# A change to a kernel

A Trainium2 kernel in Tile for eight cores. Each change is traced through the code before it is run; then its result is given, and at the end why.

## The inputs

From the reference program:

~~~python
kernel_name = 'mk_seq_postln_d1_jaxref_r8_8682ca'
_drawn_inputs = setup_float32
def setup_float32(seed: int=0):
    np.random.seed(seed)
    _w = jnp.asarray
    def _L0_attn_setup():
        import jax, jax.numpy as jnp
        import numpy as np
        import math
        B, T, E = (1, 256, 128)
        H = 16
        D = E // H
        L = 64
        key = jax.random.key(0)
        ks = jax.random.split(key, 7)
        s = lambda fan: 1.0 / math.sqrt(fan)
        return {'hidden_states': jax.random.normal(ks[0], (B, T, E), dtype=jnp.float32), 'Wq': jax.random.normal(ks[1], (E, E), dtype=jnp.float32) * s(E), 'Wk_down': jax.random.normal(ks[2], (L, E), dtype=jnp.float32) * s(E), 'Wv_down': jax.random.normal(ks[3], (L, E), dtype=jnp.float32) * s(E), 'q_to_latent': jax.random.normal(ks[4], (H, D, L), dtype=jnp.float32) * s(D), 'v_up': jax.random.normal(ks[5], (H, L, D), dtype=jnp.float32) * s(L), 'Wout': jax.random.normal(ks[6], (E, E), dtype=jnp.float32) * s(E)}
    _L0_attn_in = _L0_attn_setup()
    def _L0_ffn_setup():
        import jax, jax.numpy as jnp
        import numpy as np
        B, S, D = (4, 256, 128)
        E, H, TOP_K = (8, 256, 2)
        key = jax.random.key(0)
        k_x, k_g, k_w1, k_w2, k_w3 = jax.random.split(key, 5)
        s_d = 1.0 / np.sqrt(D)
        s_h = 1.0 / np.sqrt(H)
        return {'x': jax.random.normal(k_x, (B, S, D), dtype=jnp.float32), 'w_gate': jax.random.normal(k_g, (D, E), dtype=jnp.float32) * s_d, 'w1': jax.random.normal(k_w1, (E, D, H), dtype=jnp.float32) * s_d, 'w3': jax.random.normal(k_w3, (E, D, H), dtype=jnp.float32) * s_d, 'w2': jax.random.normal(k_w2, (E, H, D), dtype=jnp.float32) * s_h}
    _L0_ffn_in = _L0_ffn_setup()
    _d = {'L0_attn_hidden_states': _L0_attn_in['hidden_states'], 'L0_attn_Wq': _L0_attn_in['Wq'], 'L0_attn_Wk_down': _L0_attn_in['Wk_down'], 'L0_attn_Wv_down': _L0_attn_in['Wv_down'], 'L0_attn_q_to_latent': _L0_attn_in['q_to_latent'], 'L0_attn_v_up': _L0_attn_in['v_up'], 'L0_attn_Wout': _L0_attn_in['Wout'], 'L0_ffn_w_gate': _L0_ffn_in['w_gate'], 'L0_ffn_w1': _L0_ffn_in['w1'], 'L0_ffn_w3': _L0_ffn_in['w3'], 'L0_ffn_w2': _L0_ffn_in['w2']}
    _x0 = _d['L0_attn_hidden_states']
    _d['L0_attn_hidden_states'] = jax.random.normal(jax.random.fold_in(jax.random.key(0), 1), (16, 512, 128), dtype=_x0.dtype)
    del _x0
    return _d
def setup_float32(seed=0):
    import zlib
    import numpy as np
    out = dict(_drawn_inputs(seed))
    spreads = {}
    factors = {}
    for name, (base, spread) in spreads.items():
        noise = np.random.default_rng([zlib.crc32(name.encode()), seed]).standard_normal(out[name].shape)
        drawn = base * np.exp(spread * noise) if base else spread * noise
        out[name] = jnp.asarray(drawn.astype(out[name].dtype))
    for name, factor in factors.items():
        out[name] = (out[name] * factor).astype(out[name].dtype)
    return out
def setup_inputs():
    return {k: jnp.asarray(v).astype(jnp.bfloat16) for k, v in setup_float32(0).items()}
~~~

## The kernel

This version passes the check below.

~~~python
import concourse.bass as bass
import concourse.tile as tile
from concourse import mybir
BF = mybir.dt.bfloat16
F32 = mybir.dt.float32
ACT = mybir.ActivationFunctionType
ALU = mybir.AluOpType
GROUPS = [list(range(8))]
NB = 2
T = 512
H = 16
NE = 8
def input_shard_spec():
    return {"L0_attn_hidden_states": (("core_a", "core_b", "hbm"), None, None)}
def kernel(tc, ins, outs):
    nc = tc.nc
    hs = ins["L0_attn_hidden_states"]
    out = outs[0]
    with (
        tc.sbuf_pool(name="const", bufs=1) as cp,
        tc.sbuf_pool(name="work", bufs=3) as wp,
        tc.psum_pool(name="acc", bufs=1) as ap,
    ):
        warm = cp.tile([128, 512], BF, name="warm")
        nc.vector.memset(warm[:], 0.0)
        wact = cp.tile([128, 1], F32, name="wact")
        nc.scalar.activation(wact[:], warm[:, 0:1], ACT.Exp)
        identb = cp.tile([128, 128], BF, name="identb")
        nc.gpsimd.memset(identb[:], 1.0)
        nc.gpsimd.affine_select(identb[:], identb[:], pattern=[[-1, 128]], compare_op=ALU.is_equal, fill=0.0, base=0, channel_multiplier=1)
        q2l = cp.tile([128, 64], BF, name="q2l")
        nc.sync.dma_start(out=q2l[:], in_=ins["L0_attn_q_to_latent"].rearrange("h d l -> (h d) l"))
        x = [cp.tile([128, 4, 128], BF, name=f"x{b}") for b in range(NB)]
        nc.sync.dma_start(out=x[0][:].rearrange("p (f j) e -> p f j e", f=2), in_=hs[0].rearrange("(f p j) e -> p f j e", f=2, j=2))
        wkd = cp.tile([64, 128], BF, name="wkd")
        nc.sync.dma_start(out=wkd[:], in_=ins["L0_attn_Wk_down"][:, :])
        wq = cp.tile([128, 128], BF, name="wq")
        nc.sync.dma_start(out=wq[:], in_=ins["L0_attn_Wq"][:, :])
        wvd = cp.tile([64, 128], BF, name="wvd")
        nc.sync.dma_start(out=wvd[:], in_=ins["L0_attn_Wv_down"][:, :])
        vup = cp.tile([64, 16, 8], BF, name="vup")
        nc.sync.dma_start(out=vup[:], in_=ins["L0_attn_v_up"].rearrange("h l d -> l h d"))
        nc.sync.dma_start(out=x[1][:].rearrange("p (f j) e -> p f j e", f=2), in_=hs[1].rearrange("(f p j) e -> p f j e", f=2, j=2))
        wout = cp.tile([128, 128], BF, name="wout")
        nc.sync.dma_start(out=wout[:], in_=ins["L0_attn_Wout"][:, :])
        wgb = cp.tile([128, 8], BF, name="wgb")
        nc.sync.dma_start(out=wgb[:], in_=ins["L0_ffn_w_gate"][:, :])
        w1 = cp.tile([128, NE, 256], BF, name="w1")
        nc.sync.dma_start(out=w1[:], in_=ins["L0_ffn_w1"].rearrange("e d h -> d e h"))
        w3 = cp.tile([128, NE, 256], BF, name="w3")
        nc.sync.dma_start(out=w3[:], in_=ins["L0_ffn_w3"].rearrange("e d h -> d e h"))
        w2 = cp.tile([128, NE, 2, 128], BF, name="w2")
        nc.sync.dma_start(out=w2[:], in_=ins["L0_ffn_w2"].rearrange("e (c p) d -> p e c d", p=128))
        hm = cp.tile([128, 16], F32, name="hm")
        nc.gpsimd.memset(hm[:], 1.0)
        nc.gpsimd.affine_select(hm[:], hm[:], pattern=[[-8, 16]], compare_op=ALU.is_ge, fill=0.0, base=0, channel_multiplier=1)
        nc.gpsimd.affine_select(hm[:], hm[:], pattern=[[8, 16]], compare_op=ALU.is_ge, fill=0.0, base=7, channel_multiplier=-1)
        tri = cp.tile([128, 64], BF, name="tri")
        nc.gpsimd.memset(tri[:], 1.0)
        for o in (0, 64):
            nc.gpsimd.affine_select(tri[o : o + 64, :], tri[o : o + 64, :], pattern=[[1, 64]], compare_op=ALU.is_ge, fill=0.0, base=0, channel_multiplier=-1)
        vd = [cp.tile([128, 8, 8, 18], BF, name=f"vd{b}") for b in range(NB)]
        pz = [cp.tile([128, 2, 2, 2, 64], BF, name=f"pz{i}") for i in range(6)]
        xd = [cp.tile([128, 8, 2, 64], BF, name=f"xd{b}") for b in range(NB)]
        def fill_v(b):
            nc.gpsimd.memset(vd[b][:], 0.0)
            nc.gpsimd.memset(vd[b][0:64, :, :, 8:9], 1.0)
            nc.gpsimd.memset(vd[b][64:128, :, :, 17:18], 1.0)
        for t in pz:
            nc.gpsimd.memset(t[:, :, :, 0, :], 0.0)
        fill_v(0)
        km = [cp.tile([128, 8, 8, 2, 64], BF, name=f"km{b}") for b in range(NB)]
        wvT = cp.tile([128, 128], BF, name="wvT")
        wkT = cp.tile([128, 128], BF, name="wkT")
        wqT = cp.tile([128, 128], BF, name="wqT")
        woutT = cp.tile([128, 128], BF, name="woutT")
        wg = cp.tile([128, 8], F32, name="wg")
        q2lT = cp.tile([64, 128], BF, name="q2lT")
        xT = [cp.tile([128, T], BF, name=f"xT{b}") for b in range(NB)]
        qT = [cp.tile([128, T], BF, name=f"qT{b}") for b in range(NB)]
        kT = [cp.tile([128, T], BF, name=f"kT{b}") for b in range(NB)]
        pvt = [cp.tile([128, 4, 128], BF, name=f"pvt{b}") for b in range(NB)]
        x1 = [cp.tile([128, 4, 128], F32, name=f"x1{b}") for b in range(NB)]
        x1T = [cp.tile([128, T], BF, name=f"x1T{b}") for b in range(NB)]
        xg = [cp.tile([128, NE, T], BF, name=f"xg{b}") for b in range(NB)]
        gTs = [[cp.tile([128, 256], BF, name=f"gT{b}{f}") for f in range(2)] for b in range(NB)]
        sel = cp.tile([128, 4, 128], BF, name="sel")
        neghalf = cp.tile([128, 2], F32, name="neghalf")
        identf = cp.tile([128, 128], F32, name="identf")
        iota8 = cp.tile([128, 8], F32, name="iota8")
        pools = {}
        def bank(tag="misc"):
            return ap.tile([128, 512], F32, name=tag)
        def big():
            return pools["big"].tile([128, 1024], F32, name="big")
        def tpose(dst, src, copy, ps):
            r, c = src.shape[0], src.shape[1]
            psb = ps[:].bitcast(BF)
            nc.tensor.transpose(psb[0:c, 0:r], src, identb[0:r, 0:r])
            copy(dst, psb[0:c, 0:r])
        def transpose_x(b, ps):
            psb = ps[:].bitcast(BF)
            for n in range(4):
                nc.tensor.transpose(psb[:, n * 128 : (n + 1) * 128], x[b][:, n, :], identb[:])
            return xT[b][:].rearrange("c (f p j) -> c f p j", f=2, j=2), psb[:, 0:512].rearrange("c (f j p) -> c f p j", f=2, j=2)
        def dup_x(b):
            nc.gpsimd.tensor_copy(xd[b][:], xT[b][:].rearrange("p (m s) -> p m s", m=8).unsqueeze(2).to_broadcast([128, 8, 2, 64]))
        def v_mm(b, half, tag):
            ps = bank(tag)
            for m in range(4):
                nc.tensor.matmul(ps[:, m * 128 : (m + 1) * 128], lhsT=xd[b][:, half * 4 + m, :, :].rearrange("p a s -> p (a s)"), rhs=wvT[:], start=True, stop=True)
            return ps[:].rearrange("p (m q a d) -> p m q a d", m=4, q=8, a=2)
        def v_evac(b, half, src):
            m = slice(half * 4, half * 4 + 4)
            nc.vector.tensor_copy(vd[b][0:64, m, :, 0:8], src[0:64, :, :, 0, :])
            nc.vector.tensor_copy(vd[b][64:128, m, :, 9:17], src[64:128, :, :, 1, :])
        def mask_k(b, q):
            for k in range(2):
                nc.vector.tensor_scalar(km[b][:, q, :, k, :], kT[b][:].rearrange("p (m s) -> p m s", m=8), hm[:, 2 * q + k : 2 * q + k + 1], None, op0=ALU.mult)
        def score(dst, b, q, m, t0, t1):
            nc.tensor.matmul(dst, lhsT=km[b][:, q, m, :, :].rearrange("p k s -> p (k s)"), rhs=qT[b][:, t0:t1], start=True, stop=True)
        def mask(dst, src):
            shape = list(src.shape)
            m = tri[:].unsqueeze(1)
            if len(shape) == 4:
                m = m.unsqueeze(1)
            nc.vector.tensor_tensor(dst, src, m.to_broadcast(shape), op=ALU.mult)
        slot = [0]
        normed = set()
        pvq = []
        late = []
        zn = [0]
        class Part:
            def __init__(self, b, f):
                self.b, self.f, self.acc = b, f, None
            def mm(self, n, q, m, l):
                first = self.acc is None
                if first:
                    self.acc = bank("pv")
                o = self.acc[:, n * 144 + q * 18 : n * 144 + q * 18 + 18]
                nc.tensor.matmul(o, lhsT=l, rhs=vd[self.b][:, m, q, :], start=first, stop=True, skip_group_check=True)
            def normalise(self):
                rs = wp.tile([128, 2, 16], F32, name="rs")
                a4 = self.acc[:, 0:288].rearrange("p (n h d) -> p n h d", n=2, h=16)
                nc.vector.reciprocal(rs[:], a4[:, :, :, 8])
                for n in range(2):
                    nc.vector.tensor_tensor(
                        pvt[self.b][:, 2 * self.f + n, :].rearrange("p (h d) -> p h d", h=16),
                        a4[:, n, :, 0:8],
                        rs[:, n, :].unsqueeze(2).to_broadcast([128, 16, 8]),
                        op=ALU.mult,
                    )
                normed.add((self.b, self.f))
            def zz(self):
                zn[0] += 1
                return pz[zn[0] % 6]
            def pairs01(self, q):
                b, t = self.b, big()
                for i in range(2):
                    score(t[:, i * 256 : i * 256 + 256], b, q + i, 0, 0, 256)
                for i in range(2):
                    o = 512 + i * 256
                    score(t[:, o : o + 192], b, q + i, 1, 64, 256)
                    score(t[:, o + 192 : o + 256], b, q + i, 3, 192, 256)
                a, z = self.expo(t), self.zz()
                def masks():
                    d = a[:, 0:512].rearrange("p (i c s) -> p i c s", i=2, s=64)[:, :, 0, :]
                    mask(d, d)
                    mask(z[:, :, :, 1, :], a[:, 512:1024].rearrange("p (i c s) -> p i c s", i=2, s=64)[:, :, 0:4:3, :])
                l = []
                for i in range(2):
                    o = 512 + i * 256
                    l.append((0, q + i, 0, a[:, i * 256 : i * 256 + 128]))
                    l.append((1, q + i, 0, a[:, i * 256 + 128 : i * 256 + 256]))
                    l.append((0, q + i, 1, self.flat(z, i, 0)))
                    l.append((1, q + i, 1, a[:, o + 64 : o + 192]))
                    l.append((1, q + i, 3, self.flat(z, i, 1)))
                self.after(masks, l)
            def rest0(self):
                self.rest(2, 1, 128)
            def rest1(self):
                self.rest(6, 1, 384)
            def rest(self, m, n, t0):
                b, t = self.b, big()
                for q in range(8):
                    score(t[:, q * 128 : q * 128 + 128], b, q, m, t0, t0 + 128)
                a = self.expo(t)
                def masks():
                    d = a[:].rearrange("p (q c s) -> p q c s", q=8, s=64)[:, :, 0, :]
                    mask(d, d)
                self.after(masks, [(n, q, m, a[:, q * 128 : q * 128 + 128]) for q in range(8)])
            def below1(self, q):
                b, t = self.b, big()
                for m in range(4):
                    score(t[:, m * 256 : m * 256 + 256], b, q, m, 256, 512)
                a = self.expo(t)
                self.after(lambda: None, [(n, q, m, a[:, m * 256 + n * 128 : m * 256 + n * 128 + 128]) for n in range(2) for m in range(4)])
            def pairs1(self, q):
                b, t = self.b, big()
                for i in range(2):
                    o = i * 512
                    score(t[:, o : o + 256], b, q + i, 4, 256, 512)
                    score(t[:, o + 256 : o + 448], b, q + i, 5, 320, 512)
                    score(t[:, o + 448 : o + 512], b, q + i, 7, 448, 512)
                a, z = self.expo(t), self.zz()
                def masks():
                    v = a[:].rearrange("p (i c s) -> p i c s", i=2, s=64)
                    mask(v[:, :, 0, :], v[:, :, 0, :])
                    mask(z[:, :, :, 1, :], v[:, :, 4:8:3, :])
                l = []
                for i in range(2):
                    o = i * 512
                    l.append((0, q + i, 4, a[:, o : o + 128]))
                    l.append((1, q + i, 4, a[:, o + 128 : o + 256]))
                    l.append((0, q + i, 5, self.flat(z, i, 0)))
                    l.append((1, q + i, 5, a[:, o + 320 : o + 448]))
                    l.append((1, q + i, 7, self.flat(z, i, 1)))
                self.after(masks, l)
            def flat(self, z, i, k):
                return z[:, i, k, :, :].rearrange("p a s -> p (a s)")
            def expo(self, t):
                a = wp.tile([128, 1024], BF, name="a", bufs=10)
                last_exp[0] = nc.scalar.activation(a[:], t[:], ACT.Exp, scale=0.125)
                return a
            def after(self, masks, l):
                late.append(masks)
                ready = max(slot[0] + 4, 6)
                for x in l:
                    pvq.append((ready, "mm", lambda x=x: self.mm(*x)))
                end_slot()
            def last(self):
                ready = pvq[-1][0]
                pvq.append((ready, "norm", self.normalise))
                pvq.append((ready, "gap", lambda: None))
        def run_pv(k):
            n = 0
            while pvq and n < k and pvq[0][0] <= slot[0]:
                _, kind, f = pvq[0]
                if kind != "mm" and n:
                    return
                pvq.pop(0)
                f()
                n = n + 1 if kind == "mm" else k
        def run_late(keep):
            while len(late) > keep:
                late.pop(0)()
        free = []
        last_exp = [None]
        order = mybir.DependencyInfo(mybir.DependencyClass.NoSync, mybir.DependencyReason.DATA)
        active = []
        waiting = []
        finished = set()
        def step():
            if waiting and waiting[0][0] in normed and all(free or (slot[0] - f) % 2 == 1 or slot[0] - f >= 13 for f, _, _ in active):
                key, g = waiting.pop(0)
                active.append((slot[0], key, g))
            for t in list(active):
                if next(t[2], "end") == "end":
                    active.remove(t)
                    finished.add(t[1])
        def end_slot():
            step()
            run_pv(12)
            f = todo.pop(slot[0], None)
            if f is not None:
                f()
            run_late(3)
            slot[0] += 1
        todo = {}
        def layernorm(src):
            st = wp.tile([128, 2, 6], F32, name="st")
            mv = wp.tile([128, 2, 2], F32, name="mv")
            rstd = wp.tile([128, 2], F32, name="rstd")
            for i in range(2):
                nc.vector.bn_stats(st[:, i, :], src[:, i, :])
            for i in range(2):
                nc.vector.bn_aggr(mv[:, i, :], st[:, i, :])
            nc.gpsimd.tensor_scalar(rstd[:], mv[:, :, 1], 1e-5, None, op0=ALU.add)
            nc.gpsimd.tensor_tensor(rstd[:], rstd[:], neghalf[:], op=ALU.pow)
            def scale(dst, eng):
                for i in range(2):
                    eng.tensor_scalar(dst[:, i, :], src[:, i, :], mv[:, i, 0:1], rstd[:, i : i + 1], op0=ALU.subtract, op1=ALU.mult)
            return scale
        def post(b, f):
            s2 = slice(2 * f, 2 * f + 2)
            s256 = slice(256 * f, 256 * f + 256)
            psb = bank()[:].bitcast(BF)
            hT = wp.tile([128, 256], BF, name="hT")
            for n in range(2):
                nc.tensor.transpose(psb[:, n * 128 : (n + 1) * 128], pvt[b][:, 2 * f + n, :], identb[:])
            yield
            (nc.scalar.copy if free else nc.vector.tensor_copy)(hT[:], psb[:, 0:256])
            if not free:
                yield
            ps = bank()
            hTj = hT[:].rearrange("c (p j) -> c j p", j=2)
            for j in range(2):
                nc.tensor.matmul(ps[:, j * 128 : (j + 1) * 128], lhsT=hTj[:, j, :], rhs=woutT[:], start=True, stop=True)
            yield
            r = wp.tile([128, 2, 128], F32, name="r")
            nc.vector.tensor_tensor(r[:].rearrange("p n d -> p (n d)"), x[b][:, s2, :].rearrange("p n d -> p (n d)"), ps[:, 0:256], op=ALU.add)
            scale = layernorm(r)
            yield
            yield
            scale(x1[b][:, s2, :], nc.vector)
            yield
            ps = bank()
            for n in range(2):
                nc.tensor.transpose(ps[:, n * 128 : (n + 1) * 128], x1[b][:, 2 * f + n, :], identf[:])
            yield
            x1Tf = wp.tile([128, 256], F32, name="x1Tf")
            nc.vector.tensor_copy(x1Tf[:], ps[:, 0:256])
            (nc.scalar.copy if free else nc.vector.tensor_copy)(x1T[b][:, s256], ps[:, 0:256])
            if not free:
                yield
            ps = bank()
            for n in range(2):
                nc.tensor.matmul(ps[:, n * 8 : (n + 1) * 8], lhsT=x1Tf[:, n * 128 : (n + 1) * 128], rhs=wg[:], start=True, stop=True)
            yield
            lg = wp.tile([128, 2, 8], F32, name="lg")
            nc.vector.tensor_copy(lg[:].rearrange("p n e -> p (n e)"), ps[:, 0:16])
            top = wp.tile([128, 2, 8], F32, name="top")
            ix = wp.tile([128, 2, 8], mybir.dt.uint16, name="ix")
            th = wp.tile([128, 2, 2], F32, name="th2")
            m1 = wp.tile([128, 2, 8], F32, name="m1")
            m2 = wp.tile([128, 2, 8], F32, name="m2")
            g = wp.tile([128, 2, 8], BF, name="g")
            ixf = wp.tile([128, 2, 2], F32, name="ixf")
            for n in range(2):
                nc.vector.max(top[:, n, :], lg[:, n, :])
            nc.vector.tensor_tensor(th[:, :, 0:1], top[:, :, 0:1], top[:, :, 1:2], op=ALU.subtract)
            nc.scalar.activation(th[:, :, 0:1], th[:, :, 0:1], ACT.Tanh, scale=0.5)
            for n in range(2):
                nc.vector.max_index(ix[:, n, :], top[:, n, :], lg[:, n, :])
            nc.vector.tensor_copy(ixf[:], ix[:, :, 0:2])
            nc.vector.tensor_tensor(m1[:], iota8[:].unsqueeze(1).to_broadcast([128, 2, 8]), ixf[:, :, 0:1].to_broadcast([128, 2, 8]), op=ALU.is_equal)
            nc.vector.tensor_tensor(m2[:], iota8[:].unsqueeze(1).to_broadcast([128, 2, 8]), ixf[:, :, 1:2].to_broadcast([128, 2, 8]), op=ALU.is_equal)
            yield
            yield
            nc.vector.tensor_scalar(th[:, :, 1:2], th[:, :, 0:1], -0.5, 0.5, op0=ALU.mult, op1=ALU.add)
            nc.vector.tensor_scalar(th[:, :, 0:1], th[:, :, 0:1], 0.5, 0.5, op0=ALU.mult, op1=ALU.add)
            nc.vector.tensor_tensor(m2[:], m2[:], th[:, :, 1:2].to_broadcast([128, 2, 8]), op=ALU.mult)
            nc.vector.tensor_tensor(m1[:], m1[:], th[:, :, 0:1].to_broadcast([128, 2, 8]), op=ALU.mult)
            nc.vector.tensor_tensor(g[:], m1[:], m2[:], op=ALU.add)
            if not free:
                yield
            psb = bank()[:].bitcast(BF)
            for n in range(2):
                nc.tensor.transpose(psb[0:8, n * 128 : (n + 1) * 128], g[:, n, :], identb[:])
            yield
            gT = gTs[b][f]
            nc.vector.tensor_copy(gT[0:8, :], psb[0:8, 0:256])
            gd = tc.dram_tile([8, 256], BF, name=f"gd{b}{f}")
            nc.sync.dma_start(out=gd[:], in_=gT[0:8, :])
            gb = cp.tile([128, NE, 256], BF, name=f"gb{b}{f}")
            nc.sync.dma_start(out=gb[:], in_=gd[:].partition_broadcast(128))
            if (b, f) == (1, 1):
                for e in range(0, 4, 2):
                    ps = pools["unit"].tile([128, 512], F32, name="unit")
                    for i in range(2):
                        nc.tensor.matmul(ps[:, i * 256 : i * 256 + 256], lhsT=sel[:, e + i, :], rhs=gT[:], start=True, stop=True)
                    nc.vector.tensor_tensor(xg[b][:, e : e + 2, s256], ps[:].rearrange("p (e t) -> p e t", e=2), x1T[b][:, s256].unsqueeze(1).to_broadcast([128, 2, 256]), op=ALU.mult)
                    yield
            else:
                for _ in range(6):
                    yield
            for e in range(4 if (b, f) == (1, 1) else 0, NE, 4):
                eng = nc.gpsimd if (b, f) == (1, 0) or (b, f, e) == (0, 0, 4) else nc.vector
                eng.tensor_tensor(xg[b][:, e : e + 4, s256], gb[:, e : e + 4, :], x1T[b][:, s256].unsqueeze(1).to_broadcast([128, 4, 256]), op=ALU.mult)
                yield
        def up(w, b, f, e, src):
            t = pools["unit"].tile([128, 512], F32, name="unit")
            s = slice(256 * f, 256 * f + 256)
            rhs = src[b][:, s] if w is w1 else src[b][:, e, s]
            for c in range(2):
                nc.tensor.matmul(t[:, c * 256 : (c + 1) * 256], lhsT=w[:, e, c * 128 : (c + 1) * 128], rhs=rhs, start=True, stop=True)
            return t
        def down(y, e, hx):
            for j in range(2):
                for c in range(2):
                    nc.tensor.matmul(y[:, j * 128 : (j + 1) * 128], lhsT=hx[:, c * 256 + j * 128 : c * 256 + j * 128 + 128], rhs=w2[:, e, c, :], start=(e == 0 and c == 0 and j == 0), stop=(e == NE - 1 and c == 1), skip_group_check=True)
        def finish(b, f, y, eng):
            mine = cp.tile([128, 2, 128], BF, name=f"mine{b}{f}")
            every = cp.tile([128, 8, 256], BF, name=f"every{b}{f}")
            r = wp.tile([128, 2, 128], F32, name="r")
            nc.vector.tensor_tensor(r[:].rearrange("p n d -> p (n d)"), x1[b][:, 2 * f : 2 * f + 2, :].rearrange("p n d -> p (n d)"), y[:, 0:256], op=ALU.add)
            scale = layernorm(r)
            yield
            scale(mine, eng)
            with tc.collective(replica_groups=GROUPS, shared_outs=[every[:]], sems=1) as cc:
                (recv,) = cc.sems
                cc.remote_dma_broadcast_einops(every[:], mine[:].rearrange("p n d -> p (n d)"), remote_sem=recv, repeat="R p f -> S p R f")
                cc.wait_inc(recv, 16, acquire=[every[:]])
            nc.sync.dma_start(out=out.rearrange("(r b) (f p j) d -> b f p r (j d)", b=2, f=2, j=2)[b, f], in_=every[:])
        def first():
            fill = bank("pv")
            def keep_warm(n):
                for _ in range(n):
                    nc.tensor.matmul(fill[:, 0:256], lhsT=warm[:, 0:128], rhs=warm[:, 0:256], start=True, stop=True)
            keep_warm(8)
            tpose(q2lT[:], q2l[:], nc.vector.tensor_copy, big())
            keep_warm(3)
            ps = big()
            nc.tensor.matmul(ps[:, 0:128], lhsT=wkd[:], rhs=q2lT[:], start=True, stop=True)
            nc.vector.tensor_copy(wkT[:], ps[:, 0:128])
            dst, src = transpose_x(0, big())
            nc.vector.tensor_copy(dst[:, 0, :, :], src[:, 0, :, :])
            nc.scalar.copy(dst[:, 1, :, :], src[:, 1, :, :])
            dup_x(0)
            tpose(wqT[:], wq[:], nc.scalar.copy, big())
            keep_warm(4)
            ps = big()
            nc.tensor.matmul(ps[:, 0:512], lhsT=wkT[:], rhs=xT[0][:], start=True, stop=True)
            nc.scalar.copy(kT[0][:], ps[:, 0:512])
            ps = big()
            nc.tensor.matmul(ps[:, 0:512], lhsT=wqT[:], rhs=xT[0][:], start=True, stop=True)
            nc.vector.tensor_copy(qT[0][:], ps[:, 0:512])
            for q in range(3):
                mask_k(0, q)
            keep_warm(9)
            for q in range(8):
                nc.gpsimd.memset(km[1][:, q, :, :, :], 0.0)
            def side0():
                ps = bank()
                nc.tensor.matmul(ps[:, 0:128], lhsT=wvd[:], rhs=vup[:].rearrange("l h d -> l (h d)"), start=True, stop=True)
                yield
                nc.vector.tensor_copy(wvT[:], ps[:, 0:128])
                yield
                va, vb = v_mm(0, 0, "misc"), v_mm(0, 1, "pv")
                yield
                v_evac(0, 0, va)
                yield
                v_evac(0, 1, vb)
                fill_v(1)
                dst, src = transpose_x(1, bank())
                yield
                for f in range(2):
                    nc.vector.tensor_copy(dst[:, f, :, :], src[:, f, :, :])
                dup_x(1)
                yield
                ps = bank()
                nc.tensor.matmul(ps[:], lhsT=wkT[:], rhs=xT[1][:], start=True, stop=True)
                yield
                nc.vector.tensor_copy(kT[1][:], ps[:])
                for h in range(H):
                    s8 = slice(8 * h, 8 * h + 8)
                    nc.sync.dma_start(out=km[1][s8, h // 2, :, h % 2, :], in_=kT[1][s8, :].rearrange("p (m s) -> p m s", m=8))
                yield
                ps = bank()
                nc.tensor.matmul(ps[:], lhsT=wqT[:], rhs=xT[1][:], start=True, stop=True)
                yield
                nc.vector.tensor_copy(qT[1][:], ps[:])
                yield
                va = v_mm(1, 0, "misc")
                yield
                v_evac(1, 0, va)
                yield
                va = v_mm(1, 1, "misc")
                yield
                v_evac(1, 1, va)
                yield
                tpose(woutT[:], wout[:], nc.vector.tensor_copy, bank())
                nc.vector.tensor_copy(wg[:], wgb[:])
                nc.gpsimd.memset(neghalf[:], -0.5)
                nc.gpsimd.tensor_copy(identf[:], identb[:])
                nc.gpsimd.memset(gTs[1][1][:], 0.0)
                nc.gpsimd.memset(sel[:], 1.0)
                nc.gpsimd.affine_select(sel[:], sel[:], pattern=[[-1, 4], [0, 128]], compare_op=ALU.is_equal, fill=0.0, base=0, channel_multiplier=1)
                nc.gpsimd.iota(iota8[:], pattern=[[1, 8]], base=0, channel_multiplier=0, allow_small_or_imprecise_dtypes=True)
            normed.add("go")
            waiting.append(("go", side0()))
            for b, f in ((0, 1), (0, 0), (1, 0), (1, 1)):
                waiting.append(((b, f), post(b, f)))
            for k, q in ((0, 3), (2, 4), (4, 5), (6, 6), (7, 7)):
                todo[k] = lambda q=q: mask_k(0, q)
        def attention0():
            p = Part(0, 1)
            for q in range(0, 8, 2):
                p.below1(q)
                p.below1(q + 1)
                p.pairs1(q)
            p.rest1()
            p.last()
        def attention1():
            p = Part(0, 0)
            for q in range(0, 8, 2):
                p.pairs01(q)
            p.rest0()
            p.last()
            p = Part(1, 0)
            for q in range(0, 8, 2):
                p.pairs01(q)
            p.rest0()
            p.last()
            p = Part(1, 1)
            p.rest1()
            for q in range(0, 8, 2):
                if q == 6:
                    p.pairs1(q)
                p.below1(q)
                p.below1(q + 1)
                if q != 6:
                    p.pairs1(q)
            p.last()
        def second():
            pend = []
            ys = {}
            def run_down(keep):
                while len(pend) > keep:
                    b, f, e, hx = pend.pop(0)
                    if e == 0:
                        ys[b, f] = bank("pv")
                    down(ys[b, f], e, hx)
                    if e == NE - 1:
                        last = (b, f) == (1, 1)
                        active.append((-100, ("out", b, f), finish(b, f, ys[b, f], nc.vector if last else nc.gpsimd)))
            def half_slot():
                slot[0] += 1
                run_late(0)
                run_pv(100)
                step()
            def multiply(b, f, e, u):
                while (b, f) not in finished:
                    half_slot()
                t3 = up(w3, b, f, e, xg)
                hx = wp.tile([128, 512], BF, name="hx", bufs=6)
                if e % 2 == 1:
                    h3 = wp.tile([128, 512], BF, name="h3", bufs=4)
                    nc.scalar.copy(h3[:], t3[:])
                    nc.vector.tensor_tensor(hx[:], u[:], h3[:], op=ALU.mult)
                else:
                    nc.vector.tensor_tensor(hx[:], u[:], t3[:], op=ALU.mult)
                pend.append((b, f, e, hx))
                run_down(2)
            prev = None
            for b, f in ((0, 1), (0, 0), (1, 0), (1, 1)):
                for e in range(NE):
                    t1 = up(w1, b, f, e, x1T)
                    u = wp.tile([128, 512], BF, name="u", bufs=6)
                    tc.add_manual_dep(nc.scalar.activation(u[:], t1[:], ACT.Silu).ins, last_exp[0].ins.name, order, reason="order")
                    half_slot()
                    if prev is not None:
                        multiply(*prev)
                    prev = (b, f, e, u)
            multiply(*prev)
            run_down(0)
            while active:
                half_slot()
        E = mybir.EngineType
        with tc.psum_pool(name="big", bufs=3) as pools["big"]:
            with tc.manual_schedule(engines={E.PE, E.DVE, E.Activation}):
                first()
                attention0()
            with tc.manual_schedule(engines={E.PE, E.DVE, E.Activation}):
                attention1()
        with tc.psum_pool(name="unit", bufs=6, reuse_waits="tile") as pools["unit"]:
            with tc.manual_schedule(engines={E.Activation, E.Pool}):
                free.append(1)
                second()
~~~

## The check

Each version is built for the chip and then run in the instruction-level simulator with its race detector on. The run must end, and the outputs must be finite and agree with the reference within bounds. A version can fail by a data race, a semaphore race, a deadlock, NaN or inf, wrong values, a read of memory that it has not written, or a refusal by the build. The simulator fills memory that was never written with NaN and refuses most reads of bytes that still belong to an earlier tile. Tile gives a tile its slot at its first write; tiles of one tag take their slots in the order in which the code first writes them, while other ready work may be reordered; a deadlock over slots is found when the kernel is built.

## Change 1, to the kernel above

~~~diff
--- before.py
+++ after.py
@@ -131,8 +131,12 @@
         late = []
         zn = [0]
         class Part:
-            def __init__(self, b, f):
+            def __init__(self, b, f, held=False):
                 self.b, self.f, self.acc = b, f, None
+                self.held = [] if held else None
+            def release(self):
+                pvq.extend(self.held)
+                self.held = None
             def mm(self, n, q, m, l):
                 first = self.acc is None
                 if first:
@@ -219,14 +223,14 @@
             def flat(self, z, i, k):
                 return z[:, i, k, :, :].rearrange("p a s -> p (a s)")
             def expo(self, t):
-                a = wp.tile([128, 1024], BF, name="a", bufs=10)
+                a = wp.tile([128, 1024], BF, name="a", bufs=14)
                 last_exp[0] = nc.scalar.activation(a[:], t[:], ACT.Exp, scale=0.125)
                 return a
             def after(self, masks, l):
                 late.append(masks)
                 ready = max(slot[0] + 4, 6)
                 for x in l:
-                    pvq.append((ready, "mm", lambda x=x: self.mm(*x)))
+                    (pvq if self.held is None else self.held).append((ready, "mm", lambda x=x: self.mm(*x)))
                 end_slot()
             def last(self):
                 ready = pvq[-1][0]
@@ -365,7 +369,7 @@
                 for _ in range(6):
                     yield
             for e in range(4 if (b, f) == (1, 1) else 0, NE, 4):
-                eng = nc.gpsimd if (b, f) == (1, 0) or (b, f, e) == (0, 0, 4) else nc.vector
+                eng = nc.gpsimd if (b, f) == (1, 0) or (b, f, e) == (0, 1, 4) else nc.vector
                 eng.tensor_tensor(xg[b][:, e : e + 4, s256], gb[:, e : e + 4, :], x1T[b][:, s256].unsqueeze(1).to_broadcast([128, 4, 256]), op=ALU.mult)
                 yield
         def up(w, b, f, e, src):
@@ -415,7 +419,7 @@
             ps = big()
             nc.tensor.matmul(ps[:, 0:512], lhsT=wqT[:], rhs=xT[0][:], start=True, stop=True)
             nc.vector.tensor_copy(qT[0][:], ps[:, 0:512])
-            for q in range(3):
+            for q in range(2):
                 mask_k(0, q)
             keep_warm(9)
             for q in range(8):
@@ -469,24 +473,27 @@
                 nc.gpsimd.iota(iota8[:], pattern=[[1, 8]], base=0, channel_multiplier=0, allow_small_or_imprecise_dtypes=True)
             normed.add("go")
             waiting.append(("go", side0()))
-            for b, f in ((0, 1), (0, 0), (1, 0), (1, 1)):
+            for b, f in ((0, 0), (0, 1), (1, 0), (1, 1)):
                 waiting.append(((b, f), post(b, f)))
-            for k, q in ((0, 3), (2, 4), (4, 5), (6, 6), (7, 7)):
-                todo[k] = lambda q=q: mask_k(0, q)
+            for k, l in ((0, (2, 3)), (1, (4,)), (2, (5,)), (3, (6,)), (4, (7,))):
+                todo[k] = lambda l=l: [mask_k(0, q) for q in l]
         def attention0():
-            p = Part(0, 1)
-            for q in range(0, 8, 2):
-                p.below1(q)
-                p.below1(q + 1)
-                p.pairs1(q)
-            p.rest1()
-            p.last()
-        def attention1():
-            p = Part(0, 0)
+            p, p1 = Part(0, 0), Part(0, 1, held=True)
             for q in range(0, 8, 2):
                 p.pairs01(q)
+                if q < 6:
+                    p1.below1(q // 2)
             p.rest0()
             p.last()
+            p1.release()
+            p1.pairs1(0)
+            for q in range(3, 8):
+                p1.below1(q)
+                if q % 2 == 1:
+                    p1.pairs1(q - 1)
+            p1.rest1()
+            p1.last()
+        def attention1():
             p = Part(1, 0)
             for q in range(0, 8, 2):
                 p.pairs01(q)
@@ -533,7 +540,7 @@
                 pend.append((b, f, e, hx))
                 run_down(2)
             prev = None
-            for b, f in ((0, 1), (0, 0), (1, 0), (1, 1)):
+            for b, f in ((0, 0), (0, 1), (1, 0), (1, 1)):
                 for e in range(NE):
                     t1 = up(w1, b, f, e, x1T)
                     u = wp.tile([128, 512], BF, name="u", bufs=6)
~~~

### Trace

1. Hunks in order.
 - `Part.__init__`, `release`: a `held` list for queued PV matmuls, later moved into `pvq`.
 - `expo`: tag "a" goes from 10 to 14 buffers. `after` appends to `held` or `pvq`.
 - `post`: the Pool exception for `xg` moves from (0,0,4) to (0,1,4).
 - `first`: `mask_k` for q 0–1 instead of 0–2. The waiting order becomes (0,0),(0,1),(1,0),(1,1). `todo` is remapped to slots 0–4.
 - `attention0` interleaves Part(0,0) with a held Part(0,1), then finishes Part(0,1). `attention1` keeps only batch 1.
 - `second`: loop order (0,0),(0,1),(1,0),(1,1). PSUM tags touched through the new timing: "pv" and "misc", one buffer each.

2. Is `km[0]` written before each score?
 - `pairs01(0)` in slot 0 reads q 0,1, masked in `first`. The end of slot 0 masks 2,3, and slots 1, 2, 3, 4 mask 4, 5, 6, 7.
 - Slot 2 is `pairs01(2)` (q 2,3), slot 4 reads q 4,5, slot 6 reads 6,7, slot 7 (`rest0`) reads all. The held `below1` calls in slots 1, 3, 5 read q 0, 1, 2.
 - Each mask is emitted ahead of its reader, so this closes.

3. Space. Adding the printed tiles per partition gives about 135,300 bytes in `const` and about 54,400 in `work`, of which "a" is 14·2048 = 28,672. The total is near 190,000 bytes. The Trainium skill's SBUF page gives about 208 KiB usable (212,992 bytes). It fits.

4. PV queue timing, with `ready = max(slot + 4, 6)` and 12 matmuls per slot.
 - Part(0,0): 10 items each from slots 0, 2, 4, 6 with ready 6, 6, 8, 10; 8 items from slot 7 with ready 11.
 - Slot 6 pops 12. Slot 7 pops 8, since the next ready is 8. Slot 8 pops 10, slot 9 none, slot 10 pops 10, slot 11 pops 8 and returns at "norm" because `n` is 8.
 - Slot 12 runs `normalise`, so `normed` gains (0,0) in slot 12, after that slot's `step()`. Slot 13 is the gap.
 - Slots 14 and 15 run the 24 held matmuls. The "pv" bank passes from Part(0,0) to Part(0,1) after the normalise reads it; that order is clean.

5. Do 14 "a" buffers suffice?
 - One `a` is written per slot. The held tiles of slots 1, 3, 5 are last read in slots 14, 15, 15; the tiles that reuse them come later.
 - The 88 following matmuls of Part(0,1) run in slots 16–23, with norm in 24. Tile 8 is read in slot 16 and reused by 22; tile 13 is read by slot 20 and reused by 27; tile 17 is read in slot 23 and reused by 31.
 - Part(1,0) is read in slots 26–29, before tiles 32–35. This closes.

6. Is a `pz` buffer rewritten before its readers?
 - Uses fall in slots 0, 2, 4, 6, 8, 10, 13, 16, 18–21, and so on, with masks emitted three slots later.
 - Slot 0's buffer is read in slot 6 and rewritten at the end of 16. Slot 8's is read in 16 and rewritten in 23. Slot 10's is read through 18 and rewritten in 24. Closed.

7. The "misc" bank and the generators. `side0` starts in slot 0, as `active` is empty, and takes one stage per slot.
 - Stages 0, 2, 4, 6, 8, 10, 12 write a bank; the "misc" reads come in the odd stages.
 - Stage 13 is `v_evac(1, 1, va)`.
 - Stage 14, after the fourteenth yield, is `tpose(woutT[:], wout[:], nc.vector.tensor_copy, bank())`, which writes and reads a "misc" bank in one stage.
 - So `side0` is still active through slot 14.

8. Can `post(0,0)` start while `side0` is active?
 - In slot 13, `waiting[0][0]` is (0,0) and is in `normed` from step 4. The test `(slot[0] - f) % 2 == 1` gives 13 % 2 = 1, so it is admitted.
 - `active` is now [side0, post(0,0)], run in that order.
 - Slot 13: `side0` reads its last `va`; then `post` takes bank A from "misc" and transposes `pvt` into it, and yields.
 - Slot 14: `side0` goes first. PE transposes `wout` into a new "misc" tile B and DVE copies B to `woutT`. Only then does `post` resume with `nc.vector.tensor_copy` reading A into `hT`; `free` is empty, so the copy is on DVE.

9. Does B get a slot? "misc" has one buffer, so B's first write waits for A's release, and A's release waits for all its accessors, including the `hT` copy.
 - PE order: transposes into A, then the `wout` transpose into B.
 - DVE order: copy B → `woutT`, then copy A → `hT`.
 - The block is `tc.manual_schedule(engines={E.PE, E.DVE, E.Activation})`, so both engines follow the written order.
 - The cycle: the B transpose waits for the `hT` copy; the `hT` copy is behind the `woutT` copy on DVE; the `woutT` copy waits for the B transpose. Nothing breaks it.

10. Would an ordinary odd-offset overlap also lock, which would contradict the parity rule? In such an overlap the older generator only writes in that slot and reads in the next. The newer one's read precedes the older one's read on DVE, so there is no cycle. Stage 14 is different because it writes and reads before the newer generator's read.
 - In the version before the change, the 13 entries of Part(0,1) reach ready 16, so the normalise came in slot 17, after `side0` had ended in slot 14. The overlap is new.

11. Remaining places.
 - The `xg` move to Pool for (0,1,4) has SBUF operands only (`gb`, `x1T`, `xg`), legal for Pool.
 - The order in `second` matches the waiting order, and `multiply` waits until `(b, f)` is in `finished`.
 - `woutT` would be written in slot 14 and first read by `post` in slot 15, so it has no read-before-write.

12. Weighing. Masks, tile "a", `pz` and space all close. The "misc" cycle in slot 14 is fixed by the written order of PE and DVE and does not depend on timing. It is a slot cycle, so the build should report it. The one reservation is whether `manual_schedule` strictly holds DVE to the written order, since its definition is left out. The forecast is a deadlock over the "misc" bank between `side0`'s `woutT` transpose and `post(0,0)`'s first transposes.

Verdict before the run: it deadlocks (chance of passing: 8 in 100).

### Result

The version deadlocked.

~~~text
concourse.bass_interp.DeadlockException: Deadlock detected!
Tile misc_525 (needed by I-526, InstMatmult from kernel.py::99) is waiting for a slot of tag 'misc' (without tag= or offset=, a tile's tag is its name) of pool 'acc' (bufs=1); all of that tag's slots are held by misc_512.
If the tiles on a line above must be live at the same time, raise bufs= for their tag or give some of them another tag.
Core 0, ins I-527, InstTensorCopy from kernel.py::100 deadlocked waiting for instruction I-526, InstMatmult from kernel.py::99 to complete in instruction I-527
Core 0, ins I-528, InstTensorCopy from kernel.py::467 deadlocked waiting for instruction I-527, InstTensorCopy from kernel.py::100 to start in instruction I-528
Core 0, ins I-535, InstTensorCopy from kernel.py::296 deadlocked waiting for instruction I-528, InstTensorCopy from kernel.py::467 to start in instruction I-535
Core 0, ins I-537, InstMatmult from kernel.py::145 deadlocked waiting for instruction I-526, InstMatmult from kernel.py::99 to start in instruction I-537
Core 0, ins I-538, InstMatmult from kernel.py::145 deadlocked waiting for instruction I-537, InstMatmult from kernel.py::145 to start in instruction I-538
Core 0, ins I-539, InstMatmult from kernel.py::145 deadlocked waiting for instruction I-538, InstMatmult from kernel.py::145 to start in instruction I-539
Core 0, ins I-542, InstMatmult from kernel.py::145 deadlocked waiting for instruction I-541, InstMatmult from concourse/ke
~~~

## Trying a fix

Steps 8 and 9 found this. `misc_525` is B, first written by I-526; `misc_512` is A. I-527 copies `woutT`, I-528 `wg`, and I-535 copies `hT` behind them. A repair must put `side0`'s last write and read of "misc" before `post(0, 0)` takes A.

~~~diff
--- before.py
+++ after.py
@@ -463,5 +463,4 @@
                 yield
                 v_evac(1, 1, va)
-                yield
                 tpose(woutT[:], wout[:], nc.vector.tensor_copy, bank())
                 nc.vector.tensor_copy(wg[:], wgb[:])
~~~

In slot 13 `side0` now evacuates `va`, transposes `wout`, copies it and ends before `post(0, 0)` first runs. Later posts enter in slots 26 and 31, at offsets 13 and 5, so their bank writes and reads alternate. No tile is added. Part(1, 1) normalises in slot 40, before `ys[0, 0]` takes "pv". A second fault that the deadlock hid, in `second` or in slot reuse, is the remaining risk. Chance of passing: 88 in 100.

The patched version passed the check.

The run confirms that nothing else in change 1 fails the check; the patched version was not run on a chip. The patch cures the fault and keeps all of change 1, giving up only the slot between `v_evac(1, 1, va)` and the `woutT` transpose. "A repair must put" is too strong: a `yield` between that transpose and its copy would let the `hT` copy go first, though no run tested it. The try's slots 26 and 31 cover only the posts that enter in `attention1`: `post(1, 1)` enters in slot 40, in `second`. The posts' bank writes and reads need not alternate there: that block lists only Activation and Pool, so PE and DVE are not held to the written order, and the `hT` and `x1T` copies on Activation come a turn after the writes they read.

## Why change 1 failed

The deciding rule, from the message and from `tc.manual_schedule` with PE and DVE listed, is that both engines keep the written order while the first write to a one-buffer tag waits for the last use of its holder. Before the change Part(0,1) normalised in slot 17, after `side0` had ended in slot 14, so no `post` ever held "misc" while `side0` was active.

On a chip. The build stops while the instructions are being ordered, so no program exists and nothing reaches a chip.

The trace in hindsight. Steps 8 and 9 decided it: the slot 13 admission, then the slot 14 order of `side0` before `post(0,0)`. The recount of step 4 gives 12, 8, 10, 0, 10, 8 matmuls over slots 6–11 and the normalise in slot 12, as stated.

Step 9 rested on the unprinted definition of `manual_schedule`, as step 12 admitted. The result settles it: a DVE copy in the message waits for an earlier DVE copy to start, so DVE is held to written order. The patched version passes with the masks, the tile "a" count, the `pz` reuse and the space of steps 2, 3, 5 and 6 unchanged, since it differs from the failing one only by a `yield` in `side0`.

To carry over. When generators share a one-buffer PSUM tag under a fixed engine order and a change makes them overlap earlier, check for each new bank that the last use of the bank it replaces is written, on its own engine, before anything on that engine that waits for the new bank's first write. A stage that writes a new bank and copies it out in the same turn is the first place to look.
